# A change to a kernel

A Trainium2 kernel in raw Bass. Each change is traced through the code before it is run; then its result is given, and at the end why.

## The inputs

The reference program's inputs, by name, type and shape:

~~~text
L0_attn_x: float32 [16, 256, 128]
L0_attn_Wq: float32 [128, 128]
L0_attn_bq: float32 [128]
L0_attn_Wk: float32 [128, 128]
L0_attn_bk: float32 [128]
L0_attn_Wv: float32 [128, 128]
L0_attn_bv: float32 [128]
L0_attn_Wo: float32 [128, 128]
L0_attn_bo: float32 [128]
L0_attn_R: float32 [8, 8]
L0_ffn_slot_query: float32 [1, 16, 128]
L0_ffn_d_Wq: float32 [128, 128]
L0_ffn_d_Wk: float32 [128, 128]
L0_ffn_d_Wv: float32 [128, 128]
L0_ffn_d_Wo: float32 [128, 128]
L0_ffn_d_bq: float32 [128]
L0_ffn_d_bk: float32 [128]
L0_ffn_d_bv: float32 [128]
L0_ffn_d_bo: float32 [128]
L0_ffn_c_Wq: float32 [128, 128]
L0_ffn_c_Wk: float32 [128, 128]
L0_ffn_c_Wv: float32 [128, 128]
L0_ffn_c_Wo: float32 [128, 128]
L0_ffn_c_bq: float32 [128]
L0_ffn_c_bk: float32 [128]
L0_ffn_c_bv: float32 [128]
L0_ffn_c_bo: float32 [128]
L0_ffn_e_ln_g: float32 [16, 128]
L0_ffn_e_ln_b: float32 [16, 128]
L0_ffn_e_W1: float32 [16, 128, 512]
L0_ffn_e_b1: float32 [16, 512]
L0_ffn_e_Wg: float32 [16, 128, 512]
L0_ffn_e_bg: float32 [16, 512]
L0_ffn_e_W2: float32 [16, 512, 128]
L0_ffn_e_b2: float32 [16, 128]
~~~

## The kernel

This version passes the check below. Parts that the changes do not touch are left out, as marked.

~~~python
from contextlib import ExitStack
import numpy as np
import concourse.bass as bass
from concourse import mybir
F32 = mybir.dt.float32
ACT = mybir.ActivationFunctionType
ALU = mybir.AluOpType
AX = mybir.AxisListType
P = 128
NB = 16
NT = 256
H = 16
DH = P // H
# ... lines 14 to 20 stand in the diff
AQ, AK, AV, AO, DK, DV, CQ, DQ, DO, CK, CV, CO = range(12)
SLOT, GAIN, SHIFT, B2, BIAS = 0, 16, 32, 48, 64
BQ, BK, BV, BDK, BDV, BCQ, BDQ, BCK, BCV = range(BIAS, BIAS + 9)
NR = BIAS + 9
def turn(half, par, lag):
    return half * 2 + (par - lag), (par - lag) % 2, half + (par - lag) // 2
def live(half, par, lag):
    return not isinstance(half, int) or 0 <= 2 * half + par - lag < NB
def wait(eng, sem, n, most=NB):
    if isinstance(n, int):
# ... lines 31 to 33 left out
    eng.wait_ge(sem, n)
# ... lines 35 to 44 left out
def build(nc, x, a_Wq, a_bq, a_Wk, a_bk, a_Wv, a_bv, a_Wo, a_bo, R, slot, d_Wq, d_Wk, d_Wv, d_Wo,
          d_bq, d_bk, d_bv, d_bo, c_Wq, c_Wk, c_Wv, c_Wo, c_bq, c_bk, c_bv, c_bo, ln_g, ln_b,
          W1, b1, Wg, bg, W2, b2, out):
    ctx = ExitStack()
    with ctx:
        def sb(name, *shape):
            return ctx.enter_context(nc.sbuf_tensor(name, list(shape), F32))
        def sem(name):
            return ctx.enter_context(nc.semaphore(name))
        X = sb("X", P, NB, NT)
        XN2T = sb("XN2T", P, NB, NT)
        W = sb("W", P, 12, P)
        W1s = sb("W1s", P, S, FC * P)
        Wgs = sb("Wgs", P, S, FC * P)
# ... lines 59 to 66 stand in the diff
        Rrep = sb("Rrep", P, DH)
        ident = sb("ident", P, P)
        head8 = sb("head8", P, H)
# ... lines 70 to 78 stand in the diff
        WoT = sb("WoT", P, P)
        BDR = sb("BDR", P, P)
        dWvP = sb("dWvP", P, P)
        qTs = sb("qTs", P, S)
        qbd = sb("qbd", P, HS)
        Ad = sb("Ad", P, HS)
        slotb = sb("slotb", S, P)
        st1 = sb("st1", P, 2, 2, 6)
        mv1 = sb("mv1", P, 2, 2, 2)
        ve1 = sb("ve1", P, 2, 2)
        rs1 = sb("rs1", P, 2, 2)
        xn = sb("xn", P, 2, 2, P)
        xnT = sb("xnT", P, 2, NT)
        sq = sb("sq", P, 2, 2, 2 * P)
        ss = sb("ss", P, 2, 4 * H)
        ex = sb("ex", P, 2, 2, 2 * P)
        ft = sb("ft", P, 2, 2, 2 * P)
# ... lines 96 to 104 left out
        mv2 = sb("mv2", P, 2, 2, 2)
        ve2 = sb("ve2", P, 2, 2)
        rs2 = sb("rs2", P, 2, 2)
        xn2 = sb("xn2", P, 2, 2, P)
        xn2T = sb("xn2T", P, 2, NT)
        nmax = sb("nmax", P, 2, 2)
        pr = sb("pr", P, 2, 2, NT)
        psm = sb("psm", P, 2, 2)
        rps = sb("rps", P, 2, 2)
# ... lines 114 to 131 stand in the diff
        xs = xn2T
        BDk = xnT
        BDv = qzT
        flat = "p k j m -> p k (j m)"
        As = sq[:, :, 0, :]
        VWs = sq[:, :, 1, :]
        sx = ex[:, :, :, :].rearrange(flat)
        ep = ft[:, :, :, :].rearrange(flat)
        at = pr[:, :, :, :].rearrange(flat)
        atT = prT
# ... lines 142 to 145 left out
        ps = ctx.enter_context(nc.psum_tensor("ps", [P, 8, 512], F32))
        x_in = [sem(f"x_in{g}") for g in range(4)]
        w_in, e_in = sem("w_in"), sem("e_in")
        pool_own, ident_ok, masks_ok = sem("pool_own"), sem("ident_ok"), sem("masks_ok")
        su_pe, su_act, su_dve = sem("su_pe"), sem("su_act"), sem("su_dve")
        bn1_ok, mv1_ok, ve1_ok, rs1_ok, xn_ok = (sem(n) for n in ("bn1_ok", "mv1_ok", "ve1_ok", "rs1_ok", "xn_ok"))
        xbo_ok = sem("xbo_ok")
        tx_ok, xnT_ok, proj_ok, vp_ok, v_ok = (sem(n) for n in ("tx_ok", "xnT_ok", "proj_ok", "vp_ok", "v_ok"))
        sq_ok, ss_ok, ex_ok, ft_ok = (sem(n) for n in ("sq_ok", "ss_ok", "ex_ok", "ft_ok"))
        den_ok, den2_ok, rz_ok, qz_ok = (sem(n) for n in ("den_ok", "den2_ok", "rz_ok", "qz_ok"))
        kv_ok, kvm_ok, mb_ok = (sem(n) for n in ("kv_ok", "kvm_ok", "mb_ok"))
        tq_ok, qzT_ok, out_ok, x2_ok = (sem(n) for n in ("tq_ok", "qzT_ok", "out_ok", "x2_ok"))
        bn2_ok, mv2_ok, ve2_ok, rs2_ok, xn2_ok = (sem(n) for n in ("bn2_ok", "mv2_ok", "ve2_ok", "rs2_ok", "xn2_ok"))
        tx2_ok, xn2T_ok, s_ok, nmax_ok = (sem(n) for n in ("tx2_ok", "xn2T_ok", "s_ok", "nmax_ok"))
        v2p_ok, v2_ok, pr_ok, tp_ok, prT_ok = (sem(n) for n in ("v2p_ok", "v2_ok", "pr_ok", "tp_ok", "prT_ok"))
# ... lines 161 to 168 stand in the diff
        stored = [sem("stored0"), sem("stored1")]
        bdk_ok, bdv_ok, ap_ok, a_ok = (sem(n) for n in ("bdk_ok", "bdv_ok", "ap_ok", "a_ok"))
        vwp_ok, vw_ok = sem("vwp_ok"), sem("vw_ok")
        sp_ok, mx_ok, sx_ok, ep_ok = (sem(n) for n in ("sp_ok", "mx_ok", "sx_ok", "ep_ok"))
        sm_ok, rsm_ok, at_ok, tt_ok, atT_ok = (sem(n) for n in ("sm_ok", "rsm_ok", "at_ok", "tt_ok", "atT_ok"))
        op_ok, ob_ok = sem("op_ok"), sem("ob_ok")
        x_rows = x.rearrange("b (p j) d -> p b (j d)", j=2)
        out_rows = out.rearrange("b (p j) d -> p b (j d)", j=2)
        def over(ap, n):
            return ap.unsqueeze(2).broadcast_to([ap.shape[0], ap.shape[1], n])
        def under(ap, n):
            return ap.unsqueeze(1).broadcast_to([ap.shape[0], n, ap.shape[1]])
        def heads(ap, n):
            return ap.rearrange("p (m n) -> p m n", n=n)
        block = ctx.enter_context(nc.Block())
        N_SMALL = 12 + 4 + 9 + 2 + 4
        @block.sync
        def _(sp):
            for m, w in enumerate((a_Wq, a_Wk, a_Wv, a_Wo, d_Wk, d_Wv, c_Wq, d_Wq, d_Wo, c_Wk, c_Wv, c_Wo)):
                sp.dma_start(W[:, m, :], w).then_inc(w_in, 16)
            for r, t in ((SLOT, slot.rearrange("o s d -> (o s) d")), (GAIN, ln_g), (SHIFT, ln_b), (B2, b2)):
                sp.dma_start(vec[r:r + S, :], t).then_inc(w_in, 16)
# ... lines 191 to 198 stand in the diff
            sp.dma_start(Rrep[:, :], R.unsqueeze(0).broadcast_to([H, DH, DH])).then_inc(w_in, 16)
            for g in range(0, S, 4):
                sp.dma_start(W1s[:, g:g + 4, :], W1[g:g + 4].rearrange("e d f -> d e f")).then_inc(e_in, 16)
                sp.dma_start(Wgs[:, g:g + 4, :], Wg[g:g + 4].rearrange("e d f -> d e f")).then_inc(e_in, 16)
                for e in range(g, g + 4):
                    sp.dma_start(W2s[:, e], W2[e].rearrange("(c f) d -> f c d", f=P)).then_inc(e_in, 16)
            def save(half, par):
                if live(half, par, 4):
                    b, k, n = turn(half, par, 4)
                    wait(sp, xn2T_ok, b + 1)
                    sp.sem_inc(sp_carry, 1)
                    sp.dma_start(XN2T[:, b, :], xn2T[:, k, :]).then_inc(saved[k], 16)
            pipeline(sp, save, NB + LAGS1, FIRST1, NB)
            for k in range(2):
                sp.wait_ge(saved[k], 16 * NB // 2)
            sp.wait_ge(v2p_ok, NB)
            def move(half, par):
                if live(half, par, 0):
                    b, k, n = turn(half, par, 0)
                    wait(sp, sp_ok, b - 1)
                    sp.sem_inc(sp_carry, 1)
                    sp.dma_start(xs[:, k, :], XN2T[:, b, :]).then_inc(xs_in[k], 16)
                if live(half, par, 4):
                    b, k, n = turn(half, par, 4)
                    wait(sp, ob_ok, b + 1)
                    sp.sem_inc(sp_carry, 1)
                    sp.dma_start(out_rows[:, b, :], ob[:, k, :]).then_inc(stored[k], 16)
            pipeline(sp, move, NB + LAGS2, FIRST2, NB)
            for k in range(2):
                sp.wait_ge(stored[k], 16 * NB // 2)
        @block.gpsimd
        def _(pool):
            made = [0]
            def own(instruction):
                instruction.then_inc(pool_own, 1)
                made[0] += 1
                pool.wait_ge(pool_own, made[0])
            own(pool.memset(ident[:, :], 0.0))
            pool.affine_select(out=ident[:, :], in_=ident[:, :], compare_op=ALU.not_equal, fill=1.0, base=0,
                               pattern=[[-1, P]], channel_multiplier=1).then_inc(ident_ok, 1)
            own(pool.memset(head8[:, :], 1.0))
            for sign in (1, -1):
                own(pool.affine_select(out=head8[:, :], in_=head8[:, :], compare_op=ALU.is_ge, fill=0.0,
                                       base=0 if sign > 0 else DH - 1, pattern=[[-sign * DH, H]],
                                       channel_multiplier=sign))
            own(pool.memset(head16[:, :], 1.0))
            for sign in (1, -1):
                own(pool.affine_select(out=head16[:, :], in_=head16[:, :], compare_op=ALU.is_ge, fill=0.0,
                                       base=0 if sign > 0 else S - 1, pattern=[[-sign * S, P // S]],
                                       channel_multiplier=sign))
            own(pool.memset(sel3[:, :, :], 0.0))
# ... lines 250 to 259 stand in the diff
            pool.sem_inc(masks_ok, 1)
            def step(half, par):
# ... lines 262 to 270 stand in the diff
                    wait(pool, ft_ok, b + 1)
                    wait(pool, tq_ok, b - 1)
                    for j in range(2):
                        last = pool.tensor_tensor(heads(qz[:, k, j, :], DH), heads(ft[:, k, j, 0:P], DH),
                                                  over(rz[:, k, j * H:(j + 1) * H], DH), ALU.mult)
                    last.then_inc(qz_ok, 1)
# ... lines 277 to 285 stand in the diff
                                       under(a_bo_all[:, :], 2), ALU.add).then_inc(xbo_ok, 1)
                if live(half, par, 4):
                    b, k, n = turn(half, par, 4)
                    wait(pool, xn2_ok, b + 1)
                    pool.tensor_tensor(X[:, b, :].rearrange("p (j d) -> p j d", j=2),
                                       X[:, b, :].rearrange("p (j d) -> p j d", j=2),
                                       under(c_bo_all[:, :], 2), ALU.add).then_inc(xcbo_ok, 1)
            for g in range(4):
# ... lines 294 to 300 stand in the diff
            def step2(half, par):
                if live(half, par, 3):
                    b, k, n = turn(half, par, 3)
                    wait(pool, rsm_ok, b + 1)
                    wait(pool, tt_ok, b - 1)
                    for j in range(2):
                        last = pool.tensor_tensor(heads(at[:, k, j * HS:(j + 1) * HS], S),
                                                  heads(ep[:, k, j * HS:(j + 1) * HS], S),
                                                  over(rsm[:, k, j * H:(j + 1) * H], S), ALU.mult)
                    last.then_inc(at_ok, 1)
                if live(half, par, 0):
                    b, k, n = turn(half, par, 0)
                    wait(pool, ap_ok, b - 1)
                    pool.tensor_tensor(heads(BDk[:, k, :], S), under(kT[:, :, b], H), over(head8[:, :], S),
                                       ALU.mult).then_inc(bdk_ok, 1)
                if live(half, par, 2):
                    b, k, n = turn(half, par, 2)
                    wait(pool, vwp_ok, b - 1)
                    pool.tensor_tensor(heads(BDv[:, k, :], S), under(vT[:, :, b], H), over(head8[:, :], S),
                                       ALU.mult).then_inc(bdv_ok, 1)
            pool.wait_ge(kT_ok, 1)
            pool.wait_ge(vT_ok, 1)
            pipeline(pool, step2, NB + LAGS2, FIRST2, NB)
        @block.scalar
        def _(sc):
# ... lines 326 to 344 stand in the diff
                    b, k, n = turn(half, par, 2)
                    wait(sc, ex_ok, b + 1)
                    wait(sc, kv_ok, b - 1)
                    wait(sc, qz_ok, b - 1)
                    sc.activation(ft[:, k], ex[:, k], ACT.Exp).then_inc(ft_ok, 1)
                if live(half, par, 1):
                    b, k, n = turn(half, par, 1)
                    wait(sc, tx_ok, b + 1)
                    wait(sc, vp_ok, b - 1)
                    sc.activation(xnT[:, k, :], ps[:, 3, 0:NT], ACT.Copy).then_inc(xnT_ok, 1)
                if live(half, par, 3):
# ... lines 356 to 358 left out
                    sc.activation(Mb[:, k, :], ps[:, 5, NT:NT + P], ACT.Copy).then_inc(mb_ok, 1)
                    sc.activation(qzT[:, k, :], ps[:, 5, 0:NT], ACT.Copy).then_inc(qzT_ok, 1)
                if live(half, par, 5):
# ... lines 362 to 365 left out
                    for hf in range(2):
                        last = sc.activation(pr[:, k, hf, :], ps[:, 4, hf * NT:(hf + 1) * NT], ACT.Exp,
                                             bias=nmax[:, k, hf:hf + 1], accum_out=psm[:, k, hf:hf + 1])
                    last.then_inc(pr_ok, 1)
                if live(half, par, 1):
# ... lines 371 to 373 left out
                    sc.activation(sq[:, k], ps[:, 0:2, 0:2 * P], ACT.Square).then_inc(sq_ok, 1)
                    wait(sc, vp_ok, b + 1)
                    wait(sc, kv_ok, b - 1)
                    sc.activation(Vs[:, k], ps[:, 2, 0:2 * P].rearrange("p (j d) -> p j d", j=2),
                                  ACT.Copy).then_inc(v_ok, 1)
                if live(half, par, 4):
# ... lines 380 to 383 left out
                    sc.activation(xn2T[:, k, :], ps[:, 3, 0:NT], ACT.Copy).then_inc(xn2T_ok, 1)
                if live(half, par, 5):
                    b, k, n = turn(half, par, 5)
                    wait(sc, tp_ok, b + 1)
                    wait(sc, pv_ok, b - 1)
                    sc.activation(prT[:, k], ps[:, 5, :].rearrange("p (j m) -> p j m", j=2),
                                  ACT.Copy).then_inc(prT_ok, 1)
                if live(half, par, 4):
                    b, k, n = turn(half, par, 4)
                    wait(sc, v2p_ok, b + 1)
                    wait(sc, pv_ok, b - 1)
# ... lines 395 to 408 stand in the diff
                    wait(sc, tt_ok, b + 1)
                    wait(sc, op_ok, b - 1)
                    sc.activation(atT[:, k], ps[:, 4 + k, :].rearrange("p (h t) -> p h t", h=2),
                                  ACT.Copy).then_inc(atT_ok, 1)
                if live(half, par, 1):
                    b, k, n = turn(half, par, 1)
                    wait(sc, ap_ok, b + 1)
                    wait(sc, sp_ok, b - 1)
                    sc.activation(As[:, k, :], ps[:, k, 0:HS], ACT.Copy).then_inc(a_ok, 1)
                if live(half, par, 3):
# ... lines 419 to 421 left out
                    sc.activation(VWs[:, k, :], ps[:, 1 - k, 0:HS], ACT.Copy).then_inc(vw_ok, 1)
# ... lines 423 to 430 left out
        def _(ve):
            ve.wait_ge(masks_ok, 1)
            ve.wait_ge(w_in, 16 * N_SMALL)
            ve.tensor_reduce(selS[:, :], sel3[:, :, :].rearrange("p h s -> p s h"), AX.X, ALU.add)
            ve.tensor_tensor(heads(BDR[:, :], DH), under(Rrep[:, :], H), over(head8[:, :], DH), ALU.mult)
            for m in (AQ, AK, AV):
                ve.tensor_scalar(W[:, m, 0:L], W[:, m, 0:L], W[:, m, L:P], None, ALU.subtract)
            ve.tensor_tensor(slotb[:, :], vec[SLOT:SLOT + S, :], d_bo_all[:, :], ALU.add).then_inc(su_dve, 1)
            ve.wait_ge(su_pe, 1)
            ve.tensor_copy(vecT[:, :], ps[:, 7, 0:NR]).then_inc(su_dve, 1)
            ve.wait_ge(su_dve, 2)
            ve.tensor_copy(W[:, AQ:AV + 1, L], vecT[:, BQ:BV + 1]).then_inc(su_dve, 1)
            ve.wait_ge(su_act, 1)
            for m in range(3):
                last = ve.tensor_scalar(Wt[:, m, 0:L], Wt[:, m, 0:L], Wt[:, m, L:P], None, ALU.subtract)
# ... lines 446 to 452 stand in the diff
            ve.tensor_tensor(heads(qbd[:, :], S), under(qTs[:, :], H), over(head8[:, :], S),
                             ALU.mult).then_inc(su_dve, 1)
            for g in range(4):
                ve.wait_ge(x_in[g], 16)
            ve.wait_ge(su_act, 2)
            def step(half, par):
                if live(half, par, 6):
                    b, k, n = turn(half, par, 6)
                    wait(ve, pr_ok, b + 1)
# ... lines 462 to 465 left out
                    for hf in range(2):
                        last = ve.scalar_tensor_tensor(
                            out=heads(pvm[:, k, hf, hf * 64:hf * 64 + 64], DH),
                            in0=heads(ps[:, 7, hf * 64:hf * 64 + 64], DH),
                            scalar=rps[:, k, hf:hf + 1], in1=over(head16[:, :], DH), op0=ALU.mult, op1=ALU.mult)
# ... lines 471 to 476 left out
                if live(half, par, 4):
                    b, k, n = turn(half, par, 4)
                    wait(ve, rs2_ok, b + 1)
                    wait(ve, tx2_ok, b - 1)
                    for j in range(2):
                        last = ve.tensor_scalar(xn2[:, k, j, 0:L], X[:, b, j * P:j * P + L], mv2[:, k, j, 0:1],
                                                rs2[:, k, j:j + 1], ALU.subtract, ALU.mult)
                    last.then_inc(xn2_ok, 1)
                if live(half, par, 2):
                    b, k, n = turn(half, par, 2)
                    wait(ve, ft_ok, b + 1)
                    ve.tensor_reduce(den[:, k, :].rearrange("p (j h) -> p j h", j=2),
                                     ft[:, k, :, 0:P].rearrange("p j (h d) -> p j h d", d=DH), AX.X,
                                     ALU.add).then_inc(den_ok, 1)
                if live(half, par, 2):
                    b, k, n = turn(half, par, 2)
                    wait(ve, den_ok, b + 1)
                    ve.tensor_scalar(den2[:, k, :], den[:, k, :], 1e-8, None, ALU.add).then_inc(den2_ok, 1)
# ... lines 495 to 499 left out
                    ve.tensor_tensor(heads(kvm[:, k, :], DH), heads(ps[:, 6, NT:NT + P], DH), over(head8[:, :], DH),
                                     ALU.mult).then_inc(kvm_ok, 1)
                if live(half, par, 6):
                    b, k, n = turn(half, par, 6)
                    wait(ve, sel_ok, b + 1)
                    ve.tensor_scalar(aoT[:, :, b], ps[:, 7, P:P + S], 1.0, None,
                                     ALU.mult).then_inc(ao_ok, 1)
                if live(half, par, 0):
                    b, k, n = turn(half, par, 0)
                    for j in range(2):
                        last = ve.bn_stats(st1[:, k, j, :], X[:, b, j * P:(j + 1) * P])
                    last.then_inc(bn1_ok, 1)
                if live(half, par, 0):
                    b, k, n = turn(half, par, 0)
                    wait(ve, bn1_ok, b + 1)
                    wait(ve, rs1_ok, b - 1)
                    ve.sem_inc(dve_carry, 1)
                    for j in range(2):
                        last = ve.bn_aggr(mv1[:, k, j, :], st1[:, k, j, :])
                    last.then_inc(mv1_ok, 1)
                if live(half, par, 1):
                    b, k, n = turn(half, par, 1)
                    wait(ve, sq_ok, b + 1)
                    ve.tensor_reduce(ss[:, k, :].rearrange("p (j h) -> p j h", j=2),
                                     sq[:, k].rearrange("p j (h d) -> p j h d", d=DH), AX.X,
                                     ALU.add).then_inc(ss_ok, 1)
                    wait(ve, ss_ok, b + 1)
                    wait(ve, ft_ok, b - 1)
                    ve.tensor_tensor(ex[:, k].rearrange("p j (h d) -> p j h d", d=DH),
                                     ps[:, 0:2, 2 * P:4 * P].rearrange("p j (h d) -> p j h d", d=DH),
                                     ss[:, k, :].rearrange("p (j h) -> p j h", j=2).unsqueeze(3)
                                     .broadcast_to([P, 2, 2 * H, DH]), ALU.subtract).then_inc(ex_ok, 1)
                if live(half, par, 3):
# ... lines 533 to 535 left out
                    ve.tensor_tensor(X[:, b, :], ps[:, 6, 0:NT], X[:, b, :], ALU.add).then_inc(x2_ok, 1)
                if live(half, par, 3):
                    b, k, n = turn(half, par, 3)
                    wait(ve, x2_ok, b + 1)
                    ve.sem_inc(dve_carry, 1)
                    for j in range(2):
                        last = ve.bn_stats(st2[:, k, j, :], X[:, b, j * P:(j + 1) * P])
                    last.then_inc(bn2_ok, 1)
                if live(half, par, 0):
                    b, k, n = turn(half, par, 0)
                    wait(ve, rs1_ok, b + 1)
                    wait(ve, tx_ok, b - 1)
                    for j in range(2):
                        last = ve.tensor_scalar(xn[:, k, j, 0:L], X[:, b, j * P:j * P + L], mv1[:, k, j, 0:1],
                                                rs1[:, k, j:j + 1], ALU.subtract, ALU.mult)
                    last.then_inc(xn_ok, 1)
                if live(half, par, 3):
                    b, k, n = turn(half, par, 3)
                    wait(ve, bn2_ok, b + 1)
                    ve.sem_inc(dve_carry, 1)
                    for j in range(2):
# ... lines 557 to 612 stand in the diff
            ve.wait_ge(kvp_ok, 2)
            ve.tensor_scalar(vT[:, :, :].rearrange("p s b -> p (s b)"), ps[:, 7, 0:2 * P],
                             vecT[:, BCV:BCV + 1], None, ALU.add).then_inc(vT_ok, 1)
            def step2(half, par):
                if live(half, par, 3):
                    b, k, n = turn(half, par, 3)
                    wait(ve, ep_ok, b + 1)
                    ve.tensor_reduce(sm[:, k, :], heads(ep[:, k, :], S), AX.X, ALU.add).then_inc(sm_ok, 1)
                    wait(ve, sm_ok, b + 1)
                    wait(ve, at_ok, b - 1)
                    ve.reciprocal(rsm[:, k, :], sm[:, k, :]).then_inc(rsm_ok, 1)
                if live(half, par, 2):
# ... lines 625 to 629 left out
                    ve.tensor_tensor(heads(sx[:, k, :], S), heads(ps[:, 2 + k, :], S), over(mx[:, k, :], S),
                                     ALU.subtract).then_inc(sx_ok, 1)
                if live(half, par, 4):
                    b, k, n = turn(half, par, 4)
                    wait(ve, op_ok, b + 1)
                    wait(ve, stored[k], n * 16, NB * 8)
                    ve.tensor_tensor(ob[:, k, :], ps[:, 6 + k, 0:NT], X[:, b, :], ALU.add).then_inc(ob_ok, 1)
            ve.wait_ge(xcbo_ok, NB)
            pipeline(ve, step2, NB + LAGS2, FIRST2, NB)
        @block.tensor
        def _(pe):
# ... lines 641 to 647 stand in the diff
            pe.wait_ge(su_dve, 3)
            for n, m in enumerate((AQ, AK, AV, AO)):
                last = pe.transpose(ps[:, 4, n * P:(n + 1) * P], W[:, m, :], ident[:, :])
            last.then_inc(su_pe, 1)
            for n, m in enumerate((AQ, AK)):
                last = pe.matmul(ps[:, 3, n * P:(n + 1) * P], W[:, m, :], BDR[:, :], start=True, stop=True)
            last.then_inc(su_pe, 1)
            pe.matmul(ps[:, 2, 0:S], W[:, DQ, :], vecT[:, SLOT:SLOT + S], start=True,
                      stop=True).then_inc(su_pe, 1)
            pe.wait_ge(su_dve, 4)
            pe.transpose(ps[:, 1, 0:P], Wt[:, 1, :], ident[:, :]).then_inc(su_pe, 1)
            pe.matmul(ps[:, 0, 0:HS], Wt[:, 0, :], qbd[:, :], start=True, stop=True).then_inc(su_pe, 1)
            pe.wait_ge(su_act, 2)
            def step(half, par):
# ... lines 662 to 667 left out
                if live(half, par, 1):
# ... lines 669 to 672 left out
                    for j in range(2):
                        last = pe.transpose(ps[:, 3, j * P:(j + 1) * P], xn[:, k, j, :], ident[:, :])
                    last.then_inc(tx_ok, 1)
                if live(half, par, 3):
                    b, k, n = turn(half, par, 3)
                    wait(pe, qz_ok, b + 1)
                    for j in range(2):
                        last = pe.transpose(ps[:, 5, j * P:(j + 1) * P], qz[:, k, j, :], ident[:, :])
                    last.then_inc(tq_ok, 1)
                if live(half, par, 2):
# ... lines 683 to 687 left out
                    for j in range(2):
                        last = pe.matmul(ps[:, 6, NT:NT + P], Vs[:, k, j, :], ft[:, k, j, P:2 * P], start=(j == 0),
# ... lines 690 to 712 left out
                if live(half, par, 4):
# ... lines 714 to 717 left out
                    for j in range(2):
                        last = pe.transpose(ps[:, 3, j * P:(j + 1) * P], xn2[:, k, j, :], ident[:, :])
                    last.then_inc(tx2_ok, 1)
                if live(half, par, 5):
# ... lines 722 to 725 left out
                    for j in range(2):
                        for hf in range(2):
                            last = pe.transpose(ps[:, 5, j * HS + hf * P:j * HS + (hf + 1) * P],
                                                pr[:, k, hf, j * P:(j + 1) * P], ident[:, :])
# ... lines 730 to 740 left out
                if live(half, par, 4):
# ... lines 742 to 750 left out
                    for j in range(2):
                        last = pe.matmul(ps[:, 2, j * P:(j + 1) * P], xn2T[:, k, j * P:(j + 1) * P], dWvP[:, :],
                                         start=True, stop=True)
                    last.then_inc(v2p_ok, 1)
                if live(half, par, 5):
                    b, k, n = turn(half, par, 5)
                    wait(pe, prT_ok, b + 1)
                    wait(pe, v2_ok, b + 1)
                    wait(pe, ao_ok, b)
                    for hf in range(2):
                        for j in range(2):
                            last = pe.matmul(ps[:, 7, hf * 64:hf * 64 + 64], prT[:, k, j, hf * P:(hf + 1) * P],
# ... lines 763 to 808 stand in the diff
            def step2(half, par):
                if live(half, par, 2):
                    b, k, n = turn(half, par, 2)
                    wait(pe, a_ok, b + 1)
                    wait(pe, xs_in[k], (n + 1) * 16, NB * 8)
                    wait(pe, sx_ok, b - 1)
                    for j in range(2):
                        last = pe.matmul(ps[:, 2 + k, j * HS:(j + 1) * HS], xs[:, k, j * P:(j + 1) * P],
                                         As[:, k, :], start=True, stop=True)
# ... lines 818 to 824 left out
                if live(half, par, 3):
# ... lines 826 to 829 left out
                    for hf in range(2):
                        last = pe.matmul(ps[:, 1 - k, hf * P:(hf + 1) * P], BDv[:, k, hf * P:(hf + 1) * P],
                                         W[:, CO, :], start=True, stop=True)
# ... lines 833 to 843 left out
                if live(half, par, 3):
# ... lines 845 to 847 left out
                    for j in range(2):
                        for hf in range(2):
                            last = pe.transpose(ps[:, 4 + k, hf * NT + j * P:hf * NT + (j + 1) * P],
                                                at[:, k, j * HS + hf * P:j * HS + (hf + 1) * P], ident[:, :])
# ... lines 852 to 859 left out
def kernel(**inputs):
# ... lines 861 to 870 left out
    for i, (shape, dtype) in enumerate(_OUTS):
# ... lines 872 to 877 left out
~~~

## The check

Each version is built for the chip and then run in the instruction-level simulator with its race detector on. The run must end, and the outputs must be finite and agree with the reference within bounds. A version can fail by a data race, a semaphore race, a deadlock, NaN or inf, wrong values, a read of memory that it has not written, or a refusal by the build. The simulator fills memory that was never written with NaN and refuses most reads of bytes that still belong to an earlier tile.

## Change 1, to the kernel above

~~~diff
--- before.py
+++ after.py
@@ -14,7 +14,10 @@
 S = 16
 HS = H * S
 FC = 4
+F = FC * P
 EG = 4
+G = S // EG
+Q = P // EG
 L = P - 1
 EPS = 1e-5
 SC = float(1.0 / np.sqrt(DH))
@@ -59,8 +62,7 @@
         W2s = sb("W2s", P, S, FC, P)
         vec = sb("vec", NR, P)
         vecT = sb("vecT", P, NR)
-        fvec = sb("fvec", P, P)
-        fvecT = sb("fvecT", P, 2, S * FC)
+        fvec = sb("fvec", S, 2, F)
         a_bo_all = sb("a_bo_all", P, P)
         c_bo_all = sb("c_bo_all", P, P)
         d_bo_all = sb("d_bo_all", S, P)
@@ -70,9 +72,9 @@
         head16 = sb("head16", P, P // S)
         sel3 = sb("sel3", P, P // S, S)
         selS = sb("selS", P, S)
-        repS = sb("repS", S, S, NB)
-        epsT = sb("epsT", P, 2)
-        mhalf = sb("mhalf", P, 2)
+        repS = sb("repS", S, G, P)
+        epsT = sb("epsT", P, G)
+        mhalf = sb("mhalf", P, G)
         Wt = sb("Wt", P, 3, P)
         Wproj = sb("Wproj", P, 4 * P)
         WvP = sb("WvP", P, P)
@@ -114,18 +116,20 @@
         prT = sb("prT", P, 2, 2, HS)
         V2s = sb("V2s", P, 2, 2, P)
         pvm = sb("pvm", P, 2, 2, P)
-        aoT = sb("aoT", P, S, NB)
-        o1 = sb("o1", P, 2, P)
-        st3 = sb("st3", P, 2, 6)
-        mv3 = sb("mv3", P, 2, 2)
-        ve3 = sb("ve3", P, 2)
-        rs3 = sb("rs3", P, 2)
-        xh = sb("xh", P, 2, P)
-        o1b = sb("o1b", P, S, NB)
+        aoT = sb("aoT", P, S, Q)
+        st3 = sb("st3", P, G, 6)
+        mv3 = sb("mv3", P, G, 2)
+        ve3 = sb("ve3", P, G)
+        rs3 = sb("rs3", P, G)
+        xh = xn[:, :, :, :].rearrange("p k j d -> p (k j) d")
         hg = sb("hg", P, S, NB)
-        hT = sb("hT", P, S, NB)
-        ug, th, sg = ex, ft, pr
-        act = sb("act", P, 2, EG, FC, NB)
+        hT = sb("hT", P, S, Q)
+        flat3 = "p k j m -> p (k j m)"
+        th = [t[:, :, :, :].rearrange(flat3).rearrange("p (u f) -> p u f", u=2) for t in (ft, ex)]
+        sg = [t[:, :, :, :].rearrange(flat3).rearrange("p (u f) -> p u f", u=2) for t in (pr, sq)]
+        act = sb("act", P, 2, F)
+        actT = prT[:, :, :, :].rearrange("p k j m -> p k (j m)").rearrange("p k (c m) -> p k c m", c=FC)
+        o2 = xn2[:, :, :, :].rearrange("p k j d -> p (k j) d")
         o2T = sb("o2T", P, S * NB)
         kT = sb("kT", P, S, NB)
         vT = sb("vT", P, S, NB)
@@ -161,8 +165,9 @@
         pv_ok, rps_ok, pvm_ok, sel_ok, ao_ok = (sem(n) for n in ("pv_ok", "rps_ok", "pvm_ok", "sel_ok", "ao_ok"))
         xcbo_ok = sem("xcbo_ok")
         passed, dve_carry, sp_carry = sem("passed"), sem("dve_carry"), sem("sp_carry")
-        mid_pe, mid_act, mid_dve, mid_pool = sem("mid_pe"), sem("mid_act"), sem("mid_dve"), sem("mid_pool")
-        up_ok, ug_ok, th_ok, sg_ok, act_ok, y_ok = (sem(n) for n in ("up_ok", "ug_ok", "th_ok", "sg_ok", "act_ok", "y_ok"))
+        mid_pe, mid_dve, mid_pool = sem("mid_pe"), sem("mid_dve"), sem("mid_pool")
+        up_ok, th_ok, sg_ok, act_ok = (sem(n) for n in ("up_ok", "th_ok", "sg_ok", "act_ok"))
+        ta_ok, actT_ok, y_ok, o2s_ok, to_ok = (sem(n) for n in ("ta_ok", "actT_ok", "y_ok", "o2s_ok", "to_ok"))
         o2_ok, kvp_ok, kT_ok, vT_ok = (sem(n) for n in ("o2_ok", "kvp_ok", "kT_ok", "vT_ok"))
         saved = [sem("saved0"), sem("saved1")]
         xs_in = [sem("xs_in0"), sem("xs_in1")]
@@ -191,8 +196,8 @@
             for r, t in ((BQ, a_bq), (BK, a_bk), (BV, a_bv), (BDK, d_bk), (BDV, d_bv), (BCQ, c_bq),
                          (BDQ, d_bq), (BCK, c_bk), (BCV, c_bv)):
                 sp.dma_start(vec[r:r + 1, :], t.rearrange("(o d) -> o d", o=1)).then_inc(w_in, 16)
-            for r, t in ((0, b1), (S * FC, bg)):
-                sp.dma_start(fvec[r:r + S * FC, :], t.rearrange("e (c f) -> (e c) f", c=FC)).then_inc(w_in, 16)
+            for u, t in enumerate((b1, bg)):
+                sp.dma_start(fvec[:, u, :], t).then_inc(w_in, 16)
             sp.dma_start(a_bo_all[:, :], a_bo.partition_broadcast(P)).then_inc(w_in, 16)
             sp.dma_start(c_bo_all[:, :], c_bo.partition_broadcast(P)).then_inc(w_in, 16)
             sp.dma_start(d_bo_all[:, :], d_bo.partition_broadcast(S)).then_inc(w_in, 16)
@@ -250,10 +255,13 @@
             own(pool.affine_select(out=sel3[:, :, :], in_=sel3[:, :, :], compare_op=ALU.not_equal, fill=1.0,
                                    base=0, pattern=[[-S, P // S], [-1, S]], channel_multiplier=1))
             own(pool.memset(repS[:, :, :], 0.0))
-            own(pool.affine_select(out=repS[:, :, :], in_=repS[:, :, :], compare_op=ALU.not_equal, fill=1.0,
-                                   base=0, pattern=[[-1, S], [0, NB]], channel_multiplier=1))
+            each = repS[:, :, :].rearrange("p g (j b) -> p (g j) b", b=Q)
+            own(pool.affine_select(out=each, in_=each, compare_op=ALU.not_equal, fill=1.0,
+                                   base=0, pattern=[[-1, S], [0, Q]], channel_multiplier=1))
             own(pool.memset(epsT[:, :], EPS))
             own(pool.memset(mhalf[:, :], -0.5))
+            own(pool.memset(aoT[:, :, :], 0.0))
+            own(pool.memset(hT[:, :, :], 0.0))
             own(pool.memset(pvm[:, :, :, :], 0.0))
             own(pool.memset(xn[:, :, :, :], 1.0))
             own(pool.memset(xn2[:, :, :, :], 1.0))
@@ -262,9 +270,9 @@
                 if live(half, par, 4):
                     b, k, n = turn(half, par, 4)
                     wait(pool, mv2_ok, b + 1)
-                    pool.tensor_tensor(ve2[:, k, :], mv2[:, k, :, 1], epsT[:, :], ALU.add).then_inc(ve2_ok, 1)
+                    pool.tensor_tensor(ve2[:, k, :], mv2[:, k, :, 1], epsT[:, 0:2], ALU.add).then_inc(ve2_ok, 1)
                     wait(pool, ve2_ok, b + 1)
-                    pool.tensor_tensor(rs2[:, k, :], ve2[:, k, :], mhalf[:, :], ALU.pow).then_inc(rs2_ok, 1)
+                    pool.tensor_tensor(rs2[:, k, :], ve2[:, k, :], mhalf[:, 0:2], ALU.pow).then_inc(rs2_ok, 1)
                 if live(half, par, 2):
                     b, k, n = turn(half, par, 2)
                     wait(pool, rz_ok, b + 1)
@@ -277,9 +285,9 @@
                 if live(half, par, 0):
                     b, k, n = turn(half, par, 0)
                     wait(pool, mv1_ok, b + 1)
-                    pool.tensor_tensor(ve1[:, k, :], mv1[:, k, :, 1], epsT[:, :], ALU.add).then_inc(ve1_ok, 1)
+                    pool.tensor_tensor(ve1[:, k, :], mv1[:, k, :, 1], epsT[:, 0:2], ALU.add).then_inc(ve1_ok, 1)
                     wait(pool, ve1_ok, b + 1)
-                    pool.tensor_tensor(rs1[:, k, :], ve1[:, k, :], mhalf[:, :], ALU.pow).then_inc(rs1_ok, 1)
+                    pool.tensor_tensor(rs1[:, k, :], ve1[:, k, :], mhalf[:, 0:2], ALU.pow).then_inc(rs1_ok, 1)
                     wait(pool, xn_ok, b + 1)
                     pool.tensor_tensor(X[:, b, :].rearrange("p (j d) -> p j d", j=2),
                                        X[:, b, :].rearrange("p (j d) -> p j d", j=2),
@@ -294,7 +302,7 @@
                 pool.wait_ge(x_in[g], 16)
             pool.wait_ge(w_in, 16 * N_SMALL)
             pipeline(pool, step, NB + LAGS1, FIRST1, NB)
-            pool.wait_ge(mid_dve, 3)
+            pool.wait_ge(mid_dve, 1 + G)
             pool.tensor_tensor(ve3[:, :], mv3[:, :, 1], epsT[:, :], ALU.add).then_inc(mid_pool, 1)
             pool.wait_ge(mid_pool, 1)
             pool.tensor_tensor(rs3[:, :], ve3[:, :], mhalf[:, :], ALU.pow).then_inc(mid_pool, 1)
@@ -326,19 +334,17 @@
             for g in range(4):
                 sc.dma_start(X[:, 4 * g:4 * g + 4, :], x_rows[:, 4 * g:4 * g + 4, :]).then_inc(x_in[g], 16)
             sc.wait_ge(su_pe, 2)
-            sc.activation(fvecT[:, :, :], ps[:, 6, 0:P].rearrange("p (u m) -> p u m", u=2), ACT.Copy)
-            sc.wait_ge(su_pe, 3)
             sc.activation(Wt[:, :, :], ps[:, 5, 0:3 * P].rearrange("p (m n) -> p m n", m=3),
                           ACT.Copy).then_inc(su_act, 1)
-            sc.wait_ge(su_pe, 4)
+            sc.wait_ge(su_pe, 3)
             sc.activation(Wproj[:, 0:2 * P], ps[:, 4, 0:2 * P], ACT.Copy, scale=0.25)
             sc.activation(WvP[:, :], ps[:, 4, 2 * P:3 * P], ACT.Copy)
             sc.activation(WoT[:, :], ps[:, 4, 3 * P:4 * P], ACT.Copy)
-            sc.wait_ge(su_pe, 5)
+            sc.wait_ge(su_pe, 4)
             sc.activation(Wproj[:, 2 * P:4 * P], ps[:, 3, 0:2 * P], ACT.Copy, scale=SC)
+            sc.wait_ge(su_pe, 6)
+            sc.activation(dWvP[:, :], ps[:, 1, 0:P], ACT.Copy)
             sc.wait_ge(su_pe, 7)
-            sc.activation(dWvP[:, :], ps[:, 1, 0:P], ACT.Copy)
-            sc.wait_ge(su_pe, 8)
             sc.activation(Ad[:, :], ps[:, 0, 0:HS], ACT.Copy).then_inc(su_act, 1)
             def step(half, par):
                 if live(half, par, 2):
@@ -395,14 +401,21 @@
                     sc.activation(V2s[:, k], ps[:, 2, 0:2 * P].rearrange("p (j d) -> p j d", j=2),
                                   ACT.Copy).then_inc(v2_ok, 1)
             pipeline(sc, step, NB + LAGS1, FIRST1, NB)
-            sc.wait_ge(mid_pe, 1)
-            sc.activation(o1[:, :, :], ps[:, 0, 0:2 * P].rearrange("p (j d) -> p j d", j=2),
-                          ACT.Copy).then_inc(mid_act, 1)
-            for g in range(S // EG):
-                sc.wait_ge(ug_ok, g + 1)
+            def act_columns(g):
+                sc.wait_ge(ta_ok, g + 1)
+                if g >= 2:
+                    sc.wait_ge(y_ok, g - 1)
+                sc.activation(actT[:, g % 2], ps[:, 1, :].rearrange("p (c m) -> p c m", c=FC),
+                              ACT.Copy).then_inc(actT_ok, 1)
+            for g in range(G):
+                bank = 2 + 2 * (g % 3)
+                sc.wait_ge(up_ok, g + 1)
                 if g >= 2:
                     sc.wait_ge(sg_ok, g - 1)
-                sc.activation(th[:, g % 2], ug[:, g % 2], ACT.Tanh, scale=0.5).then_inc(th_ok, 1)
+                sc.activation(th[g % 2], ps[:, bank:bank + 2, :], ACT.Tanh, scale=0.5).then_inc(th_ok, 1)
+                if g >= 1:
+                    act_columns(g - 1)
+            act_columns(G - 1)
             def step2(half, par):
                 if live(half, par, 4):
                     b, k, n = turn(half, par, 4)
@@ -446,7 +459,7 @@
             last.then_inc(passed, 1)
             ve.wait_ge(passed, 1)
             ve.tensor_copy(Wt[:, :, L], vecT[:, BDK:BCQ + 1])
-            ve.wait_ge(su_pe, 6)
+            ve.wait_ge(su_pe, 5)
             ve.tensor_scalar(qTs[:, :], ps[:, 2, 0:S], vecT[:, BDQ:BDQ + 1], SC, ALU.add,
                              ALU.mult).then_inc(passed, 1)
             ve.wait_ge(passed, 2)
@@ -557,56 +570,42 @@
                         last = ve.bn_aggr(mv2[:, k, j, :], st2[:, k, j, :])
                     last.then_inc(mv2_ok, 1)
             pipeline(ve, step, NB + LAGS1, FIRST1, NB)
-            ve.wait_ge(mid_act, 1)
-            for j in range(2):
-                last = ve.bn_stats(st3[:, j, :], o1[:, j, :])
+            ve.wait_ge(mid_pe, 1)
+            for g in range(G):
+                last = ve.bn_stats(st3[:, g, :], ps[:, 0, g * P:(g + 1) * P])
             last.then_inc(mid_dve, 1)
             ve.wait_ge(mid_dve, 1)
-            ve.bn_aggr(mv3[:, 0, :], st3[:, 0, :]).then_inc(mid_dve, 1)
-            ve.bn_aggr(mv3[:, 1, :], st3[:, 1, :]).then_inc(mid_dve, 1)
+            for g in range(G):
+                ve.bn_aggr(mv3[:, g, :], st3[:, g, :]).then_inc(mid_dve, 1)
+            ve.wait_ge(mid_pool, 2)
+            for g in range(G):
+                last = ve.tensor_scalar(xh[:, g, :], ps[:, 0, g * P:(g + 1) * P], mv3[:, g, 0:1], rs3[:, g:g + 1],
+                                        ALU.subtract, ALU.mult)
+            last.then_inc(mid_dve, 1)
             ve.wait_ge(mid_pe, 2)
-            ve.tensor_tensor(o1b[:, :, :], ps[:, 1, 0:2 * P].rearrange("p (s b) -> p s b", b=NB),
-                             over(vecT[:, B2:B2 + S], NB), ALU.add)
-            ve.wait_ge(mid_pool, 2)
-            for j in range(2):
-                last = ve.tensor_scalar(xh[:, j, :], o1[:, j, :], mv3[:, j, 0:1], rs3[:, j:j + 1], ALU.subtract,
-                                        ALU.mult)
-            last.then_inc(mid_dve, 1)
-            ve.wait_ge(mid_pe, 3)
-            ve.tensor_tensor(hg[:, :, :], ps[:, 2, 0:2 * P].rearrange("p (s b) -> p s b", b=NB),
+            ve.tensor_tensor(hg[:, :, :], ps[:, 1, :].rearrange("p (s b) -> p s b", b=Q)[:, :, 0:NB],
                              over(vecT[:, GAIN:GAIN + S], NB), ALU.mult).then_inc(mid_dve, 1)
-            ve.wait_ge(mid_dve, 5)
-            ve.tensor_tensor(hT[:, :, :], hg[:, :, :], over(vecT[:, SHIFT:SHIFT + S], NB),
+            ve.wait_ge(mid_dve, G + 3)
+            ve.tensor_tensor(hT[:, :, 0:NB], hg[:, :, :], over(vecT[:, SHIFT:SHIFT + S], NB),
                              ALU.add).then_inc(mid_dve, 1)
-            n = EG * FC
-            def gate(g):
-                k = g % 2
+            for g in range(G):
+                bank = 2 + 2 * (g % 3)
                 ve.wait_ge(th_ok, g + 1)
-                if g >= 2:
-                    ve.wait_ge(act_ok, g - 1)
-                ve.scalar_tensor_tensor(out=sg[:, k], in0=th[:, k], scalar=1.0, in1=ug[:, k], op0=ALU.add,
-                                        op1=ALU.mult).then_inc(sg_ok, 1)
+                for u in range(2):
+                    last = ve.scalar_tensor_tensor(out=sg[g % 2][:, u, :], in0=th[g % 2][:, u, :], scalar=1.0,
+                                                   in1=ps[:, bank + u, :], op0=ALU.add, op1=ALU.mult)
+                last.then_inc(sg_ok, 1)
                 ve.wait_ge(sg_ok, g + 1)
                 if g >= 2:
-                    ve.wait_ge(y_ok, g - 1)
-                ve.tensor_tensor(act[:, k].rearrange("p e c b -> p (e c b)"), sg[:, k, 0, :], sg[:, k, 1, :],
-                                 ALU.mult).then_inc(act_ok, 1)
-            for g in range(S // EG):
-                k = g % 2
-                ve.wait_ge(up_ok, g + 1)
-                if g >= 2:
-                    ve.wait_ge(sg_ok, g - 1)
-                ve.tensor_tensor(ug[:, k].rearrange("p u (n b) -> p u n b", b=NB),
-                                 ps[:, 3 + k, :].rearrange("p (u n b) -> p u n b", u=2, b=NB),
-                                 fvecT[:, :, g * n:(g + 1) * n].unsqueeze(3).broadcast_to([P, 2, n, NB]),
-                                 ALU.add).then_inc(ug_ok, 1)
-                if g >= 1:
-                    gate(g - 1)
-            gate(S // EG - 1)
-            ve.wait_ge(y_ok, S // EG)
-            ve.scalar_tensor_tensor(out=o2T[:, :], in0=ps[:, 5, 0:2 * P], scalar=0.25,
-                                    in1=o1b[:, :, :].rearrange("p s b -> p (s b)"), op0=ALU.mult,
-                                    op1=ALU.add).then_inc(o2_ok, 1)
+                    ve.wait_ge(ta_ok, g - 1)
+                ve.scalar_tensor_tensor(out=act[:, g % 2], in0=sg[g % 2][:, 0, :], scalar=0.25,
+                                        in1=sg[g % 2][:, 1, :], op0=ALU.mult, op1=ALU.mult).then_inc(act_ok, 1)
+            ve.wait_ge(y_ok, G)
+            ve.tensor_copy(o2[:, :, :], ps[:, 0, :].rearrange("p (g d) -> p g d", g=G)).then_inc(o2s_ok, 1)
+            ve.wait_ge(to_ok, 1)
+            ve.tensor_tensor(o2T[:, :].rearrange("p (s b) -> p s b", b=NB),
+                             ps[:, 1, :].rearrange("p (s b) -> p s b", b=Q)[:, :, 0:NB],
+                             over(vecT[:, B2:B2 + S], NB), ALU.add).then_inc(o2_ok, 1)
             ve.wait_ge(kvp_ok, 1)
             ve.tensor_scalar(kT[:, :, :].rearrange("p s b -> p (s b)"), ps[:, 6, 0:2 * P],
                              vecT[:, BCK:BCK + 1], SC, ALU.add, ALU.mult).then_inc(kT_ok, 1)
@@ -641,7 +640,6 @@
             pe.wait_ge(ident_ok, 1)
             pe.wait_ge(w_in, 16 * N_SMALL)
             pe.transpose(ps[:, 7, 0:NR], vec[:, :], ident[0:NR, 0:NR]).then_inc(su_pe, 1)
-            pe.transpose(ps[:, 6, 0:P], fvec[:, :], ident[:, :]).then_inc(su_pe, 1)
             for n, m in enumerate((DK, DV, CQ)):
                 last = pe.transpose(ps[:, 5, n * P:(n + 1) * P], W[:, m, :], ident[:, :])
             last.then_inc(su_pe, 1)
@@ -763,46 +761,59 @@
                                              V2s[:, k, j, hf * 64:hf * 64 + 64], start=(j == 0), stop=(j == 1))
                     last.then_inc(pv_ok, 1)
             pipeline(pe, step, NB + LAGS1, FIRST1, NB)
+            for g in range(G):
+                pe.matmul(ps[:, 0, g * P:(g + 1) * P], repS[:, g, :], slotb[:, :], start=(g == 0), stop=False,
+                          skip_group_check=True)
             pe.wait_ge(ao_ok, NB)
-            ao = aoT[:, :, :].rearrange("p s b -> p (s b)")
-            rep = repS[:, :, :].rearrange("p s b -> p (s b)")
-            for j in range(2):
-                pe.matmul(ps[:, 0, j * P:(j + 1) * P], ao[:, j * P:(j + 1) * P], W[:, DO, :], start=True, stop=False)
-                last = pe.matmul(ps[:, 0, j * P:(j + 1) * P], rep[:, j * P:(j + 1) * P], slotb[:, :], start=False,
-                                 stop=True)
+            for g in range(G):
+                last = pe.matmul(ps[:, 0, g * P:(g + 1) * P],
+                                 aoT[:, g * EG:(g + 1) * EG, :].rearrange("p s b -> p (s b)"), W[:, DO, :],
+                                 start=False, stop=False, skip_group_check=True)
             last.then_inc(mid_pe, 1)
-            pe.wait_ge(mid_act, 1)
-            for j in range(2):
-                last = pe.transpose(ps[:, 1, j * P:(j + 1) * P], o1[:, j, :], ident[:, :])
-            last.then_inc(mid_pe, 1)
-            pe.wait_ge(mid_dve, 4)
-            for j in range(2):
-                last = pe.transpose(ps[:, 2, j * P:(j + 1) * P], xh[:, j, :], ident[:, :])
-            last.then_inc(mid_pe, 1)
-            pe.wait_ge(mid_dve, 6)
-            pe.wait_ge(e_in, 16 * (8 + S))
+            def hidden_bias(g):
+                for u in range(2):
+                    pe.matmul(ps[:, 2 + 2 * (g % 3) + u, :], repS[:, g, :], fvec[:, u, :], start=True, stop=False,
+                              skip_group_check=True)
             def experts_in(g):
-                if g >= 2:
-                    pe.wait_ge(ug_ok, g - 1)
-                for e in range(g * EG, (g + 1) * EG):
-                    for u, w in enumerate((W1s, Wgs)):
-                        for c in range(FC):
-                            at0 = ((u * EG + e % EG) * FC + c) * NB
-                            last = pe.matmul(ps[:, 3 + g % 2, at0:at0 + NB], w[:, e, c * P:(c + 1) * P],
-                                             hT[:, e, :], start=True, stop=True)
+                for u, w in enumerate((W1s, Wgs)):
+                    for j in range(EG):
+                        last = pe.matmul(ps[j * Q:(j + 1) * Q, 2 + 2 * (g % 3) + u, :], hT[:, g * EG + j, :],
+                                         w[:, g * EG + j, :], start=False, stop=True, skip_group_check=True)
                 last.then_inc(up_ok, 1)
             def experts_out(g):
                 pe.wait_ge(act_ok, g + 1)
-                for e in range(g * EG, (g + 1) * EG):
-                    for c in range(FC):
-                        last = pe.matmul(ps[:, 5, e * NB:(e + 1) * NB], W2s[:, e, c, :], act[:, g % 2, e % EG, c, :],
-                                         start=(c == 0), stop=(c == FC - 1))
+                if g >= 1:
+                    pe.wait_ge(actT_ok, g)
+                for c in range(FC):
+                    last = pe.transpose(ps[:, 1, c * P:(c + 1) * P], act[:, g % 2, c * P:(c + 1) * P], ident[:, :])
+                last.then_inc(ta_ok, 1)
+                pe.wait_ge(actT_ok, g + 1)
+                for c in range(FC):
+                    for j in range(EG):
+                        last = pe.matmul(ps[j * Q:(j + 1) * Q, 0, g * P:(g + 1) * P],
+                                         actT[:, g % 2, c, j * Q:(j + 1) * Q], W2s[:, g * EG + j, c, :],
+                                         start=False, stop=(c == FC - 1), skip_group_check=True)
                 last.then_inc(y_ok, 1)
-            for g in range(S // EG):
+            for g in range(3):
+                hidden_bias(g)
+            pe.wait_ge(mid_dve, G + 2)
+            for g in range(G):
+                last = pe.transpose(ps[:, 1, g * P:(g + 1) * P], xh[:, g, :], ident[:, :])
+            last.then_inc(mid_pe, 1)
+            pe.wait_ge(mid_dve, G + 4)
+            pe.wait_ge(e_in, 16 * (8 + S))
+            for g in range(G):
+                if g == 3:
+                    pe.wait_ge(sg_ok, 1)
+                    hidden_bias(3)
                 experts_in(g)
                 if g >= 1:
                     experts_out(g - 1)
-            experts_out(S // EG - 1)
+            experts_out(G - 1)
+            pe.wait_ge(o2s_ok, 1)
+            for g in range(G):
+                last = pe.transpose(ps[:, 1, g * P:(g + 1) * P], o2[:, g, :], ident[:, :])
+            last.then_inc(to_ok, 1)
             pe.wait_ge(o2_ok, 1)
             pe.matmul(ps[:, 6, 0:2 * P], W[:, CK, :], o2T[:, :], start=True, stop=True).then_inc(kvp_ok, 1)
             pe.matmul(ps[:, 7, 0:2 * P], W[:, CV, :], o2T[:, :], start=True, stop=True).then_inc(kvp_ok, 1)
~~~

### Trace

1. Hunks in order.
 - Constants: F=512, G=4, Q=32 added.
 - SBUF: `fvec` becomes [16,2,512] and `fvecT` goes. `repS` [16,4,128], `aoT` and `hT` [128,16,32], `act` [128,2,512]. `o1`, `o1b`, `ug` go. `xh` aliases `xn`, `o2` aliases `xn2`, `th` aliases `ft`/`ex`, `sg` aliases `pr`/`sq`, `actT` aliases `prT`.
 - Semaphores: `mid_act`, `ug_ok` go; `ta_ok`, `actT_ok`, `o2s_ok`, `to_ok` come.
 - SP: two `fvec` loads, still two.
 - Pool: `repS` select, memsets of `aoT`/`hT`, `epsT[:, 0:2]`, wait `1 + G`.
 - ACT: `su_pe` renumbered, tanh from PSUM, `act_columns`.
 - DVE: norm from bank 0, gating from PSUM, transposed tail.
 - PE: one setup transpose gone, new middle section on banks 0 to 7.

2. Setup counts. PE increments `su_pe`: 1 vec, 2 DK/DV/CQ, 3 the four A weights, 4 BDR products, 5 slot product, 6 the `Wt` transpose, 7 the `qbd` product. ACT waits 2, 3, 4, 6, 7 and reads banks 5, 4, 3, 1, 0; DVE waits 5 for bank 2. Each matches its producer. `N_SMALL` = 31 still holds.

3. `repS`: `each` is [16,16,32], pattern [[-1,16],[0,32]], so row s is 1 where 4g+j = s, for all 32 columns. Does PE or DVE read the new memsets too early? `own` waits for each, then `pool.sem_inc(masks_ok, 1)`; DVE begins with `ve.wait_ge(masks_ok, 1)`, and PE waits `su_dve` 3. Pads of `aoT` and `hT` are therefore zero and ordered.

4. Bank 0 before `ao_ok`. The four `slotb` matmuls precede `pe.wait_ge(ao_ok, NB)`. Could bank 0 still be read by ACT `sq` or DVE `ex` of item 15? PE has waited `qz_ok` 16; Pool waited `ft_ok` 16 and ACT `ex_ok` 16, and `ex` came after `ss_ok`, hence `sq`. The reads are over.

5. Written bits in bank 0. Only g=0 has `start=True`; M=128, so the bits of the whole bank on all quadrants clear. The Trainium skill states that later writes without the flag overwrite where clear. So g=1..3 overwrite 128 columns each, the `aoT` products add, and the expert outputs add again. No second start touches bank 0 there. DVE reads the partial sum after `mid_pe` 1, and PE next writes bank 0 only after `mid_dve` 6 and `act_ok` 1.

6. `hidden_bias(0..2)` writes banks 2..7 after `ao_ok` 16. Bank 7's last DVE read is `ao_ok`; bank 2 has `v2_ok`, bank 5 `prT_ok`, bank 4 the `pr` read behind the transposes of `pr`, bank 3 the `xn2T` copy feeding v2, bank 6 the earlier DVE reads ahead of `ao_ok` on an in-order queue. Some PE waits are left out, but these data chains cover them.

7. `mid_dve`: bn_stats 1, four bn_aggr to 5, `xh` 6, `hg` 7, `hT` 8. Pool waits 5, PE waits 6 and 8, DVE waits 7. DVE reads `mv3` as scalar after `mid_pool` 2, itself behind 5. All agree.

8. Expert loop. `experts_in(0)` adds into banks 2,3; 1 into 4,5; 2 into 6,7; 3 into 2,3 again. Before `hidden_bias(3)` stands `pe.wait_ge(sg_ok, 1)`; DVE had waited `th_ok` 1, so both readers are finished. Outputs are 32 partitions by 512 columns at 0, 32, 64, 96, legal column tiles of one bank.

9. The removed `act_ok` wait before `sg` is rewritten: is `sg[0]` overwritten at g=2 while act 0 still reads it? DVE waits `th_ok` 3; ACT issued tanh 2 after `act_columns(0)`, which waited `ta_ok` 1, and PE waited `act_ok` 1. Ordered. `act` reuse waits `ta_ok` g-1; `actT` reuse waits `y_ok` g-1; `th` reuse waits `sg_ok` g-1.

10. Deadlock walk. PE in0, in1, out0; ACT tanh0, tanh1, columns0; DVE gate0 gives `act_ok` 1, PE transposes, `ta_ok` 1, ACT copies, `y_ok` 1. In2 gives `up_ok` 3, tanh2, out1, columns1; in3 needs only `sg_ok` 1; out2, out3 follow. No cycle. Bank 1 is rewritten only after `actT_ok` g.

11. Values. `act` = 0.25·sg·sg keeps the earlier 0.25. Column g·128+32j+b gives s = 4g+j, so `o2T` takes the right 16 columns and adds B2. Pad rows carry finite biases.

12. Operands and aliases. Each `scalar_tensor_tensor` has one PSUM input. `ft`, `ex`, `pr`, `sq`, `prT`, `xn`, `xn2` have no pending reader, since `up_ok` and `mid_pe` follow the whole first pipeline. Tail: `to_ok` after `o2s_ok`, then banks 6,7 after `o2_ok`, whose gate reads are done.

13. Space. Printed allocations through `vT`, without lines 96-104: 201204 bytes per partition; change +5216 (fvec/fvecT +3072, repS, aoT, hT +1024 each, act +2048, small +96, minus 3072). If lines 96-104 allocate `den`, `den2`, `rz`, `qz`, `qzT`, `kvm`, `Mb`, `Vs`, `st2` at the sizes used, that is 9056 more: 210260. Is the limit of about 208 KiB passed? Lines 142-145 presumably hold `mx`, `sm`, `rsm`, `ob`: 2816 if fresh gives 213076, slightly over; if some alias, as their neighbours do, it fits. These lines are left out, and the skill gives the limit only as about 208 KiB, so the question stays open.

14. Forecast. No printed line shows a race, a stall or a wrong value. The riskiest new access is `hidden_bias(3)` on banks 2,3, closed by `pe.wait_ge(sg_ok, 1)`. The remaining risk is a build refusal over SBUF space, undecided by the printed lines. A pass is the likelier result.

Verdict before the run: it passes the check (chance of passing: 66 in 100).

### Result

The version passed the check.

## Why change 1 passed

A near version failed with a semaphore race:

~~~text
SemaphoreRace: DVE (I-1116) waits for semaphore $109 su_pe >= 1, which can be met by PE (I-1924) (incremented it to 1) and also by PE (I-1924) (incremented it to 1), PE (I-1925) (incremented it to 2), PE (I-1928) (incremented it to 3): on hardware the wait may pass after either.
~~~

From that version to this one:

~~~diff
--- before.py
+++ after.py
@@ -334,16 +334,16 @@
             for g in range(4):
                 sc.dma_start(X[:, 4 * g:4 * g + 4, :], x_rows[:, 4 * g:4 * g + 4, :]).then_inc(x_in[g], 16)
-            sc.wait_ge(su_pe, 3)
+            sc.wait_ge(su_pe, 2)
             sc.activation(Wt[:, :, :], ps[:, 5, 0:3 * P].rearrange("p (m n) -> p m n", m=3),
                           ACT.Copy).then_inc(su_act, 1)
-            sc.wait_ge(su_pe, 4)
+            sc.wait_ge(su_pe, 3)
             sc.activation(Wproj[:, 0:2 * P], ps[:, 4, 0:2 * P], ACT.Copy, scale=0.25)
             sc.activation(WvP[:, :], ps[:, 4, 2 * P:3 * P], ACT.Copy)
             sc.activation(WoT[:, :], ps[:, 4, 3 * P:4 * P], ACT.Copy)
-            sc.wait_ge(su_pe, 5)
+            sc.wait_ge(su_pe, 4)
             sc.activation(Wproj[:, 2 * P:4 * P], ps[:, 3, 0:2 * P], ACT.Copy, scale=SC)
+            sc.wait_ge(su_pe, 6)
+            sc.activation(dWvP[:, :], ps[:, 1, 0:P], ACT.Copy)
             sc.wait_ge(su_pe, 7)
-            sc.activation(dWvP[:, :], ps[:, 1, 0:P], ACT.Copy)
-            sc.wait_ge(su_pe, 8)
             sc.activation(Ad[:, :], ps[:, 0, 0:HS], ACT.Copy).then_inc(su_act, 1)
             def step(half, par):
@@ -460,5 +460,5 @@
             ve.wait_ge(passed, 1)
             ve.tensor_copy(Wt[:, :, L], vecT[:, BDK:BCQ + 1])
-            ve.wait_ge(su_pe, 6)
+            ve.wait_ge(su_pe, 5)
             ve.tensor_scalar(qTs[:, :], ps[:, 2, 0:S], vecT[:, BDQ:BDQ + 1], SC, ALU.add,
                              ALU.mult).then_inc(passed, 1)
@@ -641,5 +641,4 @@
             pe.wait_ge(w_in, 16 * N_SMALL)
             pe.transpose(ps[:, 7, 0:NR], vec[:, :], ident[0:NR, 0:NR]).then_inc(su_pe, 1)
-            pe.sem_inc(su_pe, 1)
             for n, m in enumerate((DK, DV, CQ)):
                 last = pe.transpose(ps[:, 5, n * P:(n + 1) * P], W[:, m, :], ident[:, :])
~~~

The easiest place to break was the count on `su_pe`. Dropping the `fvec` transpose removes one increment, so every later wait must fall by one.

The passing version does this. PE increments 1 (`vec`), 2 (DK/DV/CQ), 3 (four A weights), 4 (BDR products), 5 (slot product), 6 (`Wt` transpose), 7 (`qbd` product). ACT waits 2, 3, 4, 6, 7 and DVE waits 1 and 5. Each increment rides on a matmul or transpose through `then_inc`.

The near version kept the old numbers by adding `pe.sem_inc(su_pe, 1)` right behind the `vec` transpose. The message says DVE's wait for `su_pe >= 1` can be met after I-1924 alone, or among I-1924, I-1925 and I-1928. I-1925 is likely the bare increment and I-1924 the `vec` transpose, since three transposes ending in I-1928 follow.

The deciding rule is the Trainium skill's PSUM page: a sequencer instruction's increment waits only for dispatch of earlier work, not completion. DVE could then read `ps[:, 7, 0:NR]` before the transpose lands. The message and the skill agree. Behaviour on a chip was not run.

The trace in hindsight. The forecast was right. Step 2 decided it: it recounts `su_pe` as 1 to 7 and matches the waits that it lists (DVE's wait for 1 is not among them), and the recount agrees. It did not name why the increment should ride on the PE instruction here, not on a bare `sem_inc` right behind it. Step 12 is false in one clause: the `scalar_tensor_tensor` that writes `act` reads only `sg` in SBUF and has no PSUM input; at most one holds for each, so its conclusion stands. Step 13 recounts to 201204, +5216, 210260 and 213076. It rests on left-out lines 96-104 and 142-145, which it says; the pass settles only that this kernel fits at build. Step 6 also leaned partly on left-out PE waits; no race was reported.

To carry over. When a change removes an instruction that incremented a shared counter, renumber every later wait, and do not fill the gap with a bare increment on a PE queue whose earlier transpose may still be in flight.
